# A change to a kernel

A Trainium2 kernel in raw Bass. Each change is traced through the code before it is run; then its result is given, and at the end why.

## The inputs

From the reference program:

~~~python
kernel_name = 'mk_decoder_postln_d4_seqx_r8_b645d0'
~~~

The reference program's inputs, by name, type and shape:

~~~text
x: float32 [4, 512, 128]
ctx_1024: float32 [4, 154, 128]
mask_BxSxS2_ik1: int32 [4, 512, 154]
mask_Bx1xSxS2_bk1: bool [4, 1, 512, 154]
L0_attn_Wq: float32 [128, 128]
L0_attn_bq: float32 [128]
L0_attn_Wk: float32 [128, 128]
L0_attn_bk: float32 [128]
L0_attn_Wv: float32 [128, 128]
L0_attn_bv: float32 [128]
L0_attn_Wo: float32 [128, 128]
L0_attn_bo: float32 [128]
L0_xattn_Wq: float32 [128, 128]
L0_xattn_bq: float32 [128]
L0_xattn_Wk: float32 [128, 128]
L0_xattn_bk: float32 [128]
L0_xattn_Wv: float32 [128, 128]
L0_xattn_bv: float32 [128]
L0_xattn_gamma: float32 [128]
L0_xattn_beta: float32 [128]
L0_ffn_w1_w: float32 [512, 128]
L0_ffn_w1_s: float32 [512]
L0_ffn_w2_w: float32 [512, 128]
L0_ffn_w2_s: float32 [512]
L0_ffn_h1_w: float32 [512, 512]
L0_ffn_h1_s: float32 [512]
L0_ffn_h2_w: float32 [512, 512]
L0_ffn_h2_s: float32 [512]
L0_ffn_w3_w: float32 [128, 512]
L0_ffn_w3_s: float32 [128]
L1_attn_W_in: float32 [128, 512]
L1_attn_conv_w: float32 [256, 4]
L1_attn_conv_b: float32 [256]
L1_attn_W_x: float32 [256, 40]
L1_attn_W_dt: float32 [8, 256]
L1_attn_b_dt: float32 [256]
L1_attn_A_log: float32 [256, 16]
L1_attn_D: float32 [256]
L1_attn_W_out: float32 [256, 128]
L1_xattn_Wq: float32 [128, 128]
L1_xattn_bq: float32 [128]
L1_xattn_Wk: float32 [128, 128]
L1_xattn_bk: float32 [128]
L1_xattn_Wv: float32 [128, 128]
L1_xattn_bv: float32 [128]
L1_xattn_Wo: float32 [128, 128]
L1_xattn_bo: float32 [128]
L1_ffn_w_q: float32 [128, 512]
L1_ffn_w_k: float32 [128, 512]
L1_ffn_w_gate: float32 [128, 64]
L1_ffn_value_experts: float32 [8, 8, 128, 64]
L1_ffn_output_experts: float32 [8, 8, 64, 128]
L2_attn_w_q: float32 [128, 1024]
L2_attn_w_kv: float32 [128, 1024]
L2_attn_w_o: float32 [1024, 128]
L2_attn_k_weights: float32 [1, 16, 1, 64]
L2_xattn_Wq: float32 [128, 128]
L2_xattn_bq: float32 [128]
L2_xattn_Wk: float32 [128, 128]
L2_xattn_bk: float32 [128]
L2_xattn_Wv: float32 [128, 128]
L2_xattn_bv: float32 [128]
L2_xattn_Wo: float32 [128, 128]
L2_xattn_bo: float32 [128]
L2_ffn_dw_kernel: float32 [128, 1, 3]
L2_ffn_dw_bias: float32 [128]
L2_ffn_pw_w: float32 [128, 128]
L2_ffn_pw_b: float32 [128]
L2_ffn_router_w: float32 [8, 128]
L2_ffn_router_b: float32 [8]
L2_ffn_expert_w: float32 [8, 128, 128]
L2_ffn_expert_b: float32 [8, 128]
L2_ffn_out_w: float32 [128, 128]
L2_ffn_out_b: float32 [128]
L2_ffn_norm_w: float32 [128]
L2_ffn_ff_down_w: float32 [32, 128]
L2_ffn_ff_down_b: float32 [32]
L2_ffn_ff_up_w: float32 [128, 32]
L2_ffn_ff_up_b: float32 [128]
L3_attn_W_down: float32 [128, 128]
L3_attn_tokeys: float32 [16, 8, 8]
L3_attn_toqueries: float32 [16, 8, 8]
L3_attn_tovalues: float32 [16, 8, 8]
L3_attn_W_unify: float32 [128, 128]
L3_attn_b_unify: float32 [128]
L3_xattn_Wq: float32 [128, 128]
L3_xattn_Wk: float32 [128, 128]
L3_xattn_Wv: float32 [128, 128]
L3_xattn_Wo: float32 [128, 128]
L3_ffn_shared_gate: float32 [128, 352]
L3_ffn_shared_up: float32 [128, 352]
L3_ffn_shared_down: float32 [352, 128]
L3_ffn_routed_gate: float32 [7, 128, 352]
L3_ffn_routed_up: float32 [7, 128, 352]
L3_ffn_routed_down: float32 [7, 352, 128]
L3_ffn_Wr: float32 [128, 7]
L3_ffn_routing_bias: float32 [7]
~~~

## The kernel

This version passes the check below. Parts that the changes do not touch are left out, as marked.

~~~python
from contextlib import ExitStack, contextmanager
import numpy as np
import concourse.bass as bass
from concourse import mybir
F32 = mybir.dt.float32
BF16 = mybir.dt.bfloat16
I32 = mybir.dt.int32
U8 = mybir.dt.uint8
ACT = mybir.ActivationFunctionType
ALU = mybir.AluOpType
AX = mybir.AxisListType
P = 128
BATCH, SEQ, CTX, D = 4, 512, 154, 128
NT = SEQ // P
KT2 = CTX // 2
H, DH = 16, 8
PARTS = 3
TERMS = PARTS * PARTS
ROWS = TERMS * DH
# ... lines 20 to 140 left out
        chain(eng.tensor_copy(parts[:, 0, :], full))
        chain(eng.tensor_tensor(full, full, parts[:, 0, :], ALU.subtract))
    if last:
        chain(eng.tensor_copy(parts[:, 1, :], full))
        eng.tensor_tensor(parts[:, 2, :], full, parts[:, 1, :], ALU.subtract).then_inc(done, 1)
def self_attention(k, name, scale, biased=True):
    nc, ps = k.nc, k.ps
    G, NG, NK = 4, 4, NT
    PER_BATCH = NG * NK
    QUADS = BATCH * PER_BATCH
    LEAD = 7
    HH = H // 2
    S_RING, T_BANK, T_RING, Z_BANK, A_BANK, B_BANK = 2, 2, 3, 5, 6, 7
    SRC_AT, Q_AT, K_AT, V_AT, STACK_AT = -26, -22, -20, -2, -16
    TURN_AT, ZT_AT, ZNT_AT, Y_AT, XT_AT = -3, 5, 18, 19, 22
# ... lines 156 to 162 stand in the diff
    def group_at(J, at):
        n, r = divmod(J - at, NK)
        return n if r == 0 and 0 <= n < BATCH * NG else None
    def half_at(J, at):
        n, r = divmod(J - at, PER_BATCH // 2)
        return n if r == 0 and 0 <= n < 2 * BATCH else None
    with ExitStack() as ctx:
        def sb(n, shape, dt=F32):
            return ctx.enter_context(nc.sbuf_tensor(f"{name}_{n}", shape, dt))
        qs = sb("qs", [P, HALVES, HH, SEQ], BF16)
        ks = k.stream[:, 0:HALVES * HH * SEQ // 2].bitcast(BF16).rearrange("p (n h t) -> p n h t", n=HALVES, h=HH)
        v = sb("v", [P, 2, NK, H, VW])
        probs = sb("probs", [P, PB, G, SEQ])
        z = sb("z", [P, NG, SEQ])
        src = sb("src", [P, 2, SEQ])
        turned = sb("turned", [P, 2, SEQ])
        qf = sb("qf", [P, SEQ])
        kf = sb("kf", [P, SEQ])
        qp = sb("qp", [P, PARTS, SEQ], BF16)
        kp = sb("kp", [P, PARTS, SEQ], BF16)
        negmax = sb("negmax", [P, 4, NT, G])
        rest = sb("rest", [P, NT, G])
        mparts = sb("mparts", [P, 2, NT, PARTS, G], BF16)
        mt = sb("mt", [PARTS * G, 2, SEQ], BF16)
        inv = sb("inv", [P, NT, G, 1])
        zn = sb("zn", [P, NT, H, DH])
# ... lines 189 to 202 stand in the diff
                def take(bank, sem, n):
                    if reader[bank]:
                        pe.wait_ge(*reader[bank])
                    reader[bank] = (s[sem], n)
                def project_src(b):
                    take(A_BANK, "src_sin" if rotated else "src_ready", b + 1)
                    pe.matmul(ps[:, A_BANK, :], w(k, name, "rot" if rotated else "down"), k.xTs[:, b, :], start=True,
                              stop=True).then_inc(s["src_proj"], 1)
                def project_q(b):
                    pe.wait_ge(s["src_ready"], b + 1)
                    take(A_BANK, "q_sb", b + 1)
                    pe.matmul(ps[:, A_BANK, :], w(k, name, "wq"), src[:, b % 2, :], start=True, stop=True
                              ).then_inc(s["q_proj"], 1)
                def project_k(b):
                    take(A_BANK, "k_sb", b + 1)
                    pe.matmul(ps[:, A_BANK, :], w(k, name, "wk"), src[:, b % 2, :], start=True, stop=True
                              ).then_inc(s["k_proj"], 1)
                def project_v(b):
                    take(A_BANK, "v_sb", b + 1)
                    for t in range(NK):
                        last = pe.matmul(ps[:, A_BANK, t * D:(t + 1) * D], src[:, b % 2, t * P:(t + 1) * P],
                                         w(k, name, "wv"), start=True, stop=True)
                    last.then_inc(s["v_proj"], 1)
                def scores(J, a):
# ... lines 227 to 233 stand in the diff
                              start=True, stop=True).then_inc(s["scores"], 1)
                def turn_maxima(n):
                    pe.wait_ge(s["split"], n + 1)
                    take(A_BANK, "mt_sb", n + 1)
                    for t in range(NT):
                        last = pe.transpose(mt_ps[0:PARTS * G, t * P:(t + 1) * P],
                                            mparts[:, n % 2, t, :, :].rearrange("p a b -> p (a b)"), wb(k, "ident"))
                    last.then_inc(s["mt_ready"], 1)
                def scores_turned(J, a):
                    n, t, i = J // NK, J % NK, G * J + a
                    buf, h = n // 2 % HALVES, G * (n % 2) + a
                    if t == 0 and a == 0:
                        pe.wait_ge(s[f"mt_row_{n % 2}"], 16 * (n // 2 + 1))
                    if i >= T_RING:
                        pe.wait_ge(s["exped"], i - T_RING + 1)
                    pe.matmul(ps[:, T_BANK + i % T_RING, :], ks[:, buf, h, t * P:(t + 1) * P], qs[:, buf, h, :], start=True,
# ... lines 250 to 290 left out
                for J in range(FIRST, LAST):
# ... lines 292 to 304 left out
                    if batch_at(J, Q_AT) is not None:
                        project_q(batch_at(J, Q_AT))
# ... lines 307 to 317 left out
            def _(act):
# ... lines 319 to 335 left out
                def copy_q(b):
                    act.wait_ge(s["q_proj"], b + 1)
                    if b == 1:
                        act.wait_ge(s["first_parts"], 1)
                    if b >= 2:
                        act.wait_ge(s["q_parts"], b - 1)
                    act.activation(qf[:, :], ps[:, A_BANK, :], ACT.Identity, bias=w(k, name, "bq") if biased else 0.0
                                   ).then_inc(s["q_sb"], 1)
                def copy_k(b):
                    act.wait_ge(s["k_proj"], b + 1)
                    if b == 1:
                        act.wait_ge(s["first_parts"], 2)
                    if b >= 2:
                        act.wait_ge(s["k_parts"], b - 1)
                    act.activation(kf[:, :], ps[:, A_BANK, :], ACT.Identity, bias=w(k, name, "bk") if biased else 0.0
                                   ).then_inc(s["k_sb"], 1)
                def copy_z(n):
                    act.wait_ge(s["weighed"], NK * (n + 1))
                    if n >= NG:
                        act.wait_ge(s["zt_ready"], n - NG + 1)
                    act.copy(z[:, n % NG, :], ps[:, Z_BANK, :]).then_inc(s["z_out"], 1)
                def copy_zn(b):
                    act.wait_ge(s["znT_ready"], b + 1)
                    if b:
                        act.wait_ge(s["y_ready"], b)
                    act.copy(out_t[:, :], ps[:, B_BANK, :]).then_inc(s["znT_sb"], 1)
                def copy_x(b):
# ... lines 363 to 376 stand in the diff
                            exponentials(J, a)
                        if a == 0:
                            if group_at(J, TURN_AT + 1) is not None:
                                copy_maxima(group_at(J, TURN_AT + 1))
                            if batch_at(J, SRC_AT + 1) is not None and not rotated:
                                copy_src(batch_at(J, SRC_AT + 1))
                            if batch_at(J, Q_AT + 1) is not None:
                                copy_q(batch_at(J, Q_AT + 1))
                            if batch_at(J, K_AT + 1) is not None:
                                copy_k(batch_at(J, K_AT + 1))
                            if batch_at(J, ZNT_AT + 1) is not None:
                                copy_zn(batch_at(J, ZNT_AT + 1))
                            if batch_at(J, XT_AT + 1) is not None:
                                copy_x(batch_at(J, XT_AT + 1))
                    if group_at(J, ZT_AT - 1) is not None:
                        copy_z(group_at(J, ZT_AT - 1))
            @block.gpsimd
            def _(pool):
                chain = Chain(pool, s["pool_chain"])
                def clear(n):
                    pool.memset(qs[64:P, n].rearrange("p h t -> p (h t)").bitcast(F32), 0.0).then_inc(s["q_cleared"], 1)
                    pool.memset(ks[64:P, n].rearrange("p h t -> p (h t)").bitcast(F32), TWO_ONES).then_inc(s["k_cleared"], 1)
                    pool.wait_ge(s["q_cleared"], n + 1)
                    pool.wait_ge(s["k_cleared"], n + 1)
                def turn_src(b):
                    pool.tensor_tensor(turned[:, 0, :], k.xTs[:, b, :], w(k, name, "cos"), ALU.mult).then_inc(s["src_cos"], 1)
                    pool.wait_ge(s["src_cos"], b + 1)
                def add_src(b):
                    pool.wait_ge(s["src_sin"], b + 1)
                    if b >= 2:
                        pool.wait_ge(s["v_proj"], b - 1)
                    pool.tensor_tensor(src[:, b % 2, :], turned[:, 0, :], turned[:, 1, :], ALU.add).then_inc(s["src_ready"], 1)
                    pool.wait_ge(s["src_ready"], b + 1)
                def rstd(n):
                    pool.wait_ge(s["var_ready"], n)
                    pool.tensor_scalar(k.vareps[:, :], k.mv[:, :, 1], EPS, None, ALU.add).then_inc(s["eps_added"], 1)
                    pool.wait_ge(s["eps_added"], n)
                    pool.tensor_tensor(k.rstd[:, :], k.vareps[:, :], k.minus_half, ALU.pow).then_inc(s["rstd_ready"], 1)
                    pool.wait_ge(s["rstd_ready"], n)
# ... lines 416 to 430 stand in the diff
                    if batch_at(J, Y_AT + 1) is not None:
                        rstd(batch_at(J, Y_AT + 1) + 1)
                    if batch_at(J, SRC_AT) is not None and rotated:
                        turn_src(batch_at(J, SRC_AT))
                    if batch_at(J, SRC_AT + 1) is not None and rotated:
                        add_src(batch_at(J, SRC_AT + 1))
                    if batch_at(J, SRC_AT + 2) == 0:
                        for n in range(HALVES):
                            clear(n)
                    if batch_at(J, Q_AT + 1):
                        q_parts(batch_at(J, Q_AT + 1), True)
                    if batch_at(J, Q_AT + 2):
                        q_parts(batch_at(J, Q_AT + 2), False)
                    if batch_at(J, K_AT + 1):
                        k_parts(batch_at(J, K_AT + 1))
            @block.vector
            def _(dve):
# ... lines 448 to 463 left out
                def pad_v():
                    chain(dve.memset(v[:, :, :, :, :], 0.0))
                    chain(dve.memset(v[:, :, :, :, DH:DH + 1], 1.0))
                def values(b):
                    dve.wait_ge(s["v_proj"], b + 1)
                    if b >= 2:
                        dve.wait_ge(s["weighed"], PER_BATCH * (b - 1))
                    for t in range(NK):
                        out = v[:, b % 2, t, :, 0:DH]
# ... lines 473 to 483 left out
                def normalize(n):
# ... lines 485 to 489 left out
                    chain(dve.reciprocal(inv[:, :, :, :], zq[:, :, :, DH:DH + 1]))
                    dve.tensor_tensor(zn[:, :, g * G:(g + 1) * G, :], zq[:, :, :, 0:DH],
                                      inv[:, :, :, :].to_broadcast([P, NT, G, DH]), ALU.mult).then_inc(s["zn_ready"], 1)
# ... lines 493 to 511 left out
                for J in range(FIRST, LAST):
                    if batch_at(J, Q_AT + 1) == 0:
                        dve.wait_ge(s["q_sb"], 1)
                        split_parts(dve, chain, qf[:, :], qp, True, True, s["first_parts"])
                    if batch_at(J, K_AT + 1) == 0:
                        dve.wait_ge(s["k_sb"], 1)
                        split_parts(dve, chain, kf[:, :], kp, True, True, s["first_parts"])
# ... lines 519 to 525 left out
                    if group_at(J, ZT_AT + 1) is not None:
                        normalize(group_at(J, ZT_AT + 1))
                    for a in range(G):
                        if 0 <= J + LEAD < QUADS:
                            maxima(J, a)
                        if batch_at(J, Y_AT + 1) is not None and a == 1:
                            add_out(batch_at(J, Y_AT + 1))
                        if batch_at(J, Y_AT + 2) is not None and a == 1:
                            b = batch_at(J, Y_AT + 2)
                            scaled(k.xs[:, b], b + 1).then_inc(s["x_ready"], 1)
            @block.sync
            def _(sp):
                def put_maxima(n):
                    sp.wait_ge(s["mt_sb"], n + 1)
                    sp.dma_start(qs[ROWS:ROWS + PARTS, n // 2 % HALVES, n % 2 * G:(n % 2 + 1) * G, :], mt[:, n % 2, :]
# ... lines 541 to 557 stand in the diff
                        sp.dma_start(qs[DH * c:DH * (c + 1), buf, :, :], qp[parts_of(n), c, :]
# ... lines 559 to 572 stand in the diff
                        sp.dma_start(qs[ROWS:ROWS + PARTS, buf, :, :], qs[96:96 + PARTS, buf, :, :]
                                     ).then_inc(s[f"turned_{n % HALVES}"], 16)
                    for to, at, rows_ in ((N, DH, 2 * DH), (N + 2 * DH, 0, DH), (2 * N, 2 * DH, DH), (2 * N + DH, 0, 2 * DH)):
# ... lines 576 to 584 stand in the diff
                        sp.dma_start(ks[to:to + N, buf, :, :], ks[0:N, buf, :, :]).then_inc(s[f"turned_{n % HALVES}"], 16)
# ... lines 586 to 598 stand in the diff
def cross_attention(k, name, scale, biased=True, masks=None, scrambled=False):
    nc, ps = k.nc, k.ps
    G, NG, NK, KV = 4, 4, 2, KT2
    PER_BATCH = NG * NK
    QUADS = BATCH * PER_BATCH
    LEAD = 5
    HH = H // 2
    S_RING, T_BANK, T_RING, Z_BANK, A_BANK, B_BANK = 2, 2, 3, 5, 6, 7
# ... lines 607 to 613 stand in the diff
        return b if r == 0 and 0 <= b < BATCH else None
    def group_at(J, at):
        n, r = divmod(J - at, NK)
        return n if r == 0 and 0 <= n < BATCH * NG else None
    def half_at(J, at):
        n, r = divmod(J - at, PER_BATCH // 2)
        return n if r == 0 and 0 <= n < 2 * BATCH else None
    with ExitStack() as ctx:
        def sb(n, shape, dt=F32):
            return ctx.enter_context(nc.sbuf_tensor(f"{name}_{n}", shape, dt))
        qs = sb("qs", [P, 2, H, SEQ], BF16)
        ks = sb("ks", [P, 2, H, CTX], BF16)
        v = sb("v", [P, 2, NK, H, VW])
        probs = sb("probs", [P, PB, G, SEQ])
        z = sb("z", [P, NG, SEQ])
        qf = sb("qf", [P, SEQ])
        kf = sb("kf", [P, CTX])
        qp = sb("qp", [P, 2, PARTS, SEQ], BF16)
        kp = sb("kp", [P, 2, PARTS, CTX], BF16)
# ... lines 633 to 635 left out
        mt = sb("mt", [PARTS * G, 2, SEQ], BF16)
        inv = sb("inv", [P, NT, G, 1])
        zn = sb("zn", [P, NT, H, DH])
        out_t = sb("out_t", [P, SEQ])
        x_bias = k.src[:, :].rearrange("p (t d) -> p t d", t=NT)
        mt_ps = ps[:, A_BANK, :].bitcast(BF16)
        if masks:
            masked = sb("masked", [P, 2, 2, CTX], BF16)
            mask_q = sb("mask_q", [P, 2, NT, CTX], BF16)
            mask_k = sb("mask_k", [KV, 2, NK, SEQ], BF16)
            wide_q = sb("raw_q", [P, masks[0].shape[2]], I32)
            wide_k = sb("raw_k", [KV, masks[1].shape[2]], I32)
            raw_q, raw_k = wide_q[:, :], wide_k[:, :]
            if masks[0].shape[2] != NT * CTX:
                raw_q, raw_k = raw_q.bitcast(U8), raw_k.bitcast(U8)
# ... lines 651 to 664 stand in the diff
                def take(bank, sem, n):
                    if reader[bank]:
                        pe.wait_ge(*reader[bank])
                    reader[bank] = (s[sem], n)
                def project_q(b):
                    take(A_BANK, "q_sb", b + 1)
                    pe.matmul(ps[:, A_BANK, :], w(k, name, "wq"), k.xTs[:, b, :], start=True, stop=True
                              ).then_inc(s["q_proj"], 1)
                def project_k(b):
                    take(A_BANK, "k_sb", b + 1)
                    pe.matmul(ps[:, A_BANK, 0:CTX], w(k, name, "wk"), k.ctxTs[:, b, :], start=True, stop=True
                              ).then_inc(s["k_proj"], 1)
                def project_v(b):
                    take(A_BANK, "v_sb", b + 1)
                    for t in range(NK):
                        last = pe.matmul(ps[0:KV, A_BANK, t * D:(t + 1) * D], k.ctxTs[:, b, t * KV:(t + 1) * KV],
                                         w(k, name, "wv"), start=True, stop=True)
                    last.then_inc(s["v_proj"], 1)
                def scores(J, a):
                    hh, u, i = 2 * (J + LEAD) + a // 2, a % 2, 4 * (J + LEAD) + a
# ... lines 685 to 691 stand in the diff
                        qt = 2 * u + p
                        last = pe.matmul(ps[:, i % S_RING, 256 * p:256 * p + CTX], qs[:, b % 2, h, qt * P:(qt + 1) * P],
                                         ks[:, b % 2, h, :], start=p == 0, stop=True, skip_group_check=True)
                    last.then_inc(s["scores"], 1)
                def turn_maxima(n):
                    pe.wait_ge(s["split"], n + 1)
                    take(A_BANK, "mt_sb", n + 1)
                    for t in range(NT):
                        last = pe.transpose(mt_ps[0:PARTS * G, t * P:(t + 1) * P],
                                            mparts[:, n % 2, t, :, :].rearrange("p a b -> p (a b)"), wb(k, "ident"))
                    last.then_inc(s["mt_ready"], 1)
                def scores_turned(J, a):
                    n, t, i = J // NK, J % NK, G * J + a
                    b, h = n // NG, G * (n % NG) + a
                    if t == 0 and a == 0:
# ... lines 707 to 712 left out
                    last = pe.matmul(out, ks[:, b % 2, h, t * KV:(t + 1) * KV], qs[:, b % 2, h, :], start=True, stop=not masks)
# ... lines 714 to 755 left out
                for J in range(FIRST, LAST):
# ... lines 757 to 767 left out
                    if batch_at(J, Q_AT) is not None:
                        project_q(batch_at(J, Q_AT))
# ... lines 770 to 780 left out
            def _(act):
# ... lines 782 to 793 left out
                def copy_q(b):
                    act.wait_ge(s["q_proj"], b + 1)
                    if b == 1:
                        act.wait_ge(s["first_parts"], 1)
                    if b >= 2:
                        act.wait_ge(s["q_parts"], b - 1)
# ... lines 800 to 805 left out
                def copy_k(b):
                    act.wait_ge(s["k_proj"], b + 1)
                    if b == 1:
                        act.wait_ge(s["first_parts"], 2)
                    if b >= 2:
                        act.wait_ge(s["k_parts"], b - 1)
                    act.activation(kf[:, :], ps[:, A_BANK, 0:CTX], ACT.Identity, bias=w(k, name, "bk") if biased else 0.0
                                   ).then_inc(s["k_sb"], 1)
                def copy_z(n):
                    act.wait_ge(s["weighed"], NK * (n + 1))
                    if n >= NG:
                        act.wait_ge(s["zt_ready"], n - NG + 1)
                    act.copy(z[:, n % NG, :], ps[:, Z_BANK, :]).then_inc(s["z_out"], 1)
                def copy_zn(b):
                    act.wait_ge(s["znT_ready"], b + 1)
                    if b:
                        act.wait_ge(s["y_ready"], b)
                    act.copy(out_t[:, :], ps[:, B_BANK, :]).then_inc(s["znT_sb"], 1)
                def copy_x(b):
# ... lines 825 to 836 stand in the diff
                    for a in range(G):
                        if 0 <= J < QUADS:
                            exponentials(J, a)
                        if a == 0:
                            if group_at(J, TURN_AT + 1) is not None:
                                copy_maxima(group_at(J, TURN_AT + 1))
                            if batch_at(J, Q_AT + 1) is not None:
                                copy_q(batch_at(J, Q_AT + 1))
                            if batch_at(J, K_AT + 1) is not None:
                                copy_k(batch_at(J, K_AT + 1))
                            if batch_at(J, ZNT_AT + 1) is not None and not scrambled:
                                copy_zn(batch_at(J, ZNT_AT + 1))
                            if batch_at(J, XT_AT + 1) is not None:
                                copy_x(batch_at(J, XT_AT + 1))
                    if group_at(J, ZT_AT - 1) is not None:
                        copy_z(group_at(J, ZT_AT - 1))
            @block.gpsimd
            def _(pool):
                chain = Chain(pool, s["pool_chain"])
                for n in range(4):
                    buf, heads = n // 2, slice(HH * (n % 2), HH * (n % 2) + HH)
                    pool.memset(qs[64:P, buf, heads].rearrange("p h t -> p (h t)").bitcast(F32), 0.0).then_inc(s["q_cleared"], 1)
                    if n < 2:
                        pool.memset(ks[64:P, n].rearrange("p h t -> p (h t)").bitcast(F32), TWO_ONES).then_inc(s["k_cleared"], 1)
                pool.wait_ge(s["k_cleared"], 2)
                pool.wait_ge(s["q_cleared"], 4)
                def rstd(n):
                    pool.wait_ge(s["var_ready"], n)
                    pool.tensor_scalar(k.vareps[:, :], k.mv[:, :, 1], EPS, None, ALU.add).then_inc(s["eps_added"], 1)
                    pool.wait_ge(s["eps_added"], n)
                    pool.tensor_tensor(k.rstd[:, :], k.vareps[:, :], k.minus_half, ALU.pow).then_inc(s["rstd_ready"], 1)
                    pool.wait_ge(s["rstd_ready"], n)
                def q_parts(b, first):
                    if first:
# ... lines 871 to 877 stand in the diff
                def k_parts(b):
                    pool.wait_ge(s["k_sb"], b + 1)
                    split_parts(pool, chain, kf[:, :], kp[:, b % 2], True, True, s["k_parts"])
                    pool.wait_ge(s["k_parts"], b)
                def add_bias(b):
                    if b:
                        pool.wait_ge(s["y_read"], b)
                    pool.tensor_tensor(x_bias[:, :, :], k.xs[:, b], w(k, name, "bo").unsqueeze(1).to_broadcast([P, NT, D]),
                                       ALU.add).then_inc(s["biased"], 1)
                    pool.wait_ge(s["biased"], b + 1)
                for J in range(FIRST, LAST):
                    if batch_at(J, ZT_AT) is not None and c_bias:
                        add_bias(batch_at(J, ZT_AT))
                    if scrambled:
                        if batch_at(J, Y_AT) is not None:
# ... lines 893 to 897 left out
                    if batch_at(J, Q_AT + 1):
                        q_parts(batch_at(J, Q_AT + 1), True)
                    if batch_at(J, Q_AT + 2):
                        q_parts(batch_at(J, Q_AT + 2), False)
                    if batch_at(J, K_AT + 1):
                        k_parts(batch_at(J, K_AT + 1))
            @block.vector
            def _(dve):
# ... lines 906 to 931 left out
                def pad_v():
                    chain(dve.memset(v[:, :, :, :, :], 0.0))
                    chain(dve.memset(v[0:KV, :, :, :, DH:DH + 1], 1.0))
                def values(b):
                    dve.wait_ge(s["v_proj"], b + 1)
                    if b >= 2:
                        dve.wait_ge(s["weighed"], PER_BATCH * (b - 1))
                    for t in range(NK):
                        out = v[0:KV, b % 2, t, :, 0:DH]
# ... lines 941 to 946 left out
                def mask(b, which):
                    if which == "mask_q":
                        dve.wait_ge(s["masks_in"], 32 * (b + 1))
                    if b >= 2:
                        dve.wait_ge(s["scores" if which == "mask_q" else "scoresT"], 4 * PER_BATCH * (b - 1))
                    out, raw = (mask_q[:, b % 2], raw_q) if which == "mask_q" else (mask_k[:, b % 2], raw_k)
                    dve.tensor_scalar(out, raw, 0.0, MASKED, masks[2], ALU.mult).then_inc(s[which], 1)
                def normalize(n):
# ... lines 955 to 959 left out
                    chain(dve.reciprocal(inv[:, :, :, :], zq[:, :, :, DH:DH + 1]))
                    dve.tensor_tensor(zn[:, :, g * G:(g + 1) * G, :], zq[:, :, :, 0:DH],
                                      inv[:, :, :, :].to_broadcast([P, NT, G, DH]), ALU.mult).then_inc(s["zn_ready"], 1)
# ... lines 963 to 1004 left out
                for J in range(FIRST, LAST):
                    if batch_at(J, Q_AT + 1) == 0:
                        dve.wait_ge(s["q_sb"], 1)
                        split_parts(dve, chain, qf[:, :], qp[:, 0], True, True, s["first_parts"])
                    if batch_at(J, K_AT + 1) == 0:
                        dve.wait_ge(s["k_sb"], 1)
                        split_parts(dve, chain, kf[:, :], kp[:, 0], True, True, s["first_parts"])
# ... lines 1012 to 1038 left out
                            scaled(k.xs[:, b], 2 * b + 2 if scrambled else b + 1).then_inc(s["x_ready"], 1)
            @block.sync
            def _(sp):
                def put_maxima(n):
                    b, g = n // NG, n % NG
                    sp.wait_ge(s["mt_sb"], n + 1)
                    sp.dma_start(qs[ROWS:ROWS + PARTS, b % 2, g * G:(g + 1) * G, :], mt[:, n % 2, :]
                                 ).then_inc(s[f"mt_row_{n % 2}"], 16)
                def masks_in(b):
                    if b:
                        sp.wait_ge(s["mask_q"], b)
                        sp.wait_ge(s["mask_k"], b)
                    sp.dma_start(wide_q[:, :], masks[0][b]).then_inc(s["masks_in"], 16)
                    sp.dma_start(wide_k[:, :], masks[1][b]).then_inc(s["masks_in"], 16)
                def heads_of(n):
# ... lines 1054 to 1066 stand in the diff
                    if n >= 4:
                        sp.wait_ge(s["scoresT"], HALF_UNITS * (n - 3))
                    for c in range(PARTS):
                        sp.dma_start(qs[DH * c:DH * (c + 1), buf, heads, :], qp[parts_of(n), buf, c, :]
# ... lines 1071 to 1084 stand in the diff
                        sp.dma_start(qs[ROWS:ROWS + PARTS, buf, heads, :], qs[96:96 + PARTS, buf, heads, :]
                                     ).then_inc(s[f"turned_{n % 4}"], 16)
                    for to, at, rows_ in ((N, DH, 2 * DH), (N + 2 * DH, 0, DH), (2 * N, 2 * DH, DH), (2 * N + DH, 0, 2 * DH)):
                        sp.dma_start(qs[to:to + rows_, buf, heads, :], qs[at:at + rows_, buf, heads, :]
                                     ).then_inc(s[f"turned_{n % 4}"], 16)
# ... lines 1090 to 1096 stand in the diff
                        sp.dma_start(ks[to:to + N, buf, heads, :], ks[0:N, buf, heads, :]).then_inc(s[f"turned_{n % 4}"], 16)
                for J in range(FIRST, LAST):
                    if group_at(J, TURN_AT + 1) is not None:
# ... lines 1100 to 1112 stand in the diff
def residual(k, dve, chain, s, b, y, read=None):
    ins = dve.tensor_tensor(k.resid[:, :, :], y, k.xs[:, b], ALU.add)
    if read:
        ins.then_inc(s[read], 1)
        dve.wait_ge(s[read], b + 1)
    else:
        chain(ins)
    statistics(k, dve, chain, s)
def statistics(k, dve, chain, s):
    for t in range(NT):
        last = dve.bn_stats(k.stats[:, t, :], k.resid[:, t, :])
    chain(last)
    for t in range(NT):
        last = dve.bn_aggr(k.mv[:, t, :], k.stats[:, t, :])
    last.then_inc(s["var_ready"], 1)
# ... lines 1128 to 1267 left out
def mamba(k):
    nc, ps = k.nc, k.ps
    name, J, N, R = "L1m", 2, 16, 8
    TAPS, RING, C_RING, B_RING, LEAD = 4, 6, 3, 3, 2
    ROWS3 = PARTS * 2 * N
    ALL = BATCH * N
# ... lines 1274 to 1277 left out
    FIRST, LAST = XI_AT, (BATCH - 1) * N + LAST_AT
# ... lines 1279 to 1282 left out
    def batch_at(S, at):
        b, r = divmod(S - at, N)
        return b if r == 0 and 0 <= b < BATCH else None
    with ExitStack() as ctx:
# ... lines 1287 to 1293 left out
        aneg = sb("aneg", [P, J * N])
# ... lines 1295 to 1307 left out
        with phase(k, "chain", "pool_chain", "xi_ready", "xi_sb", "padded", "taps_ready", "conv_ready", "xc_sb", "xd_ready",
# ... lines 1309 to 1313 left out
            def _(pe):
# ... lines 1315 to 1319 left out
                def spread_b(i):
                    b, n = i // N, i % N
# ... lines 1322 to 1327 left out
                def spread_c(i):
                    b, n = i // N, i % N
                    if i >= C_RING:
                        pe.wait_ge(s["hc_ready"], J * (i - C_RING + 1))
                    pe.matmul(ps[:, C_BANK + i % C_RING, :],
                              wb(k, "stacked", ROWS3)[:, N + n:N + n + 1].to_broadcast([ROWS3, P]), bc[:, b % 2, :],
                              start=True, stop=True).then_inc(s["c_ready"], 1)
                def sums(i):
                    n = i % N
                    for j in range(J):
                        pe.wait_ge(s["hc_ready"], J * i + j + 1)
                        if n == 0 and j == 0 and i:
                            pe.wait_ge(s["y_in"], i // N)
                        pe.matmul(ps[:, SUM_BANK + j, :], k.ident, hc[:, (J * i + j) % RING, :], start=n == 0, stop=n == N - 1
# ... lines 1342 to 1413 left out
            def _(act):
# ... lines 1415 to 1451 left out
                def decay(i):
                    b, n = i // N, i % N
# ... lines 1454 to 1457 left out
                    for j in range(J):
# ... lines 1459 to 1461 left out
                        act.activation(da[:, m % RING, :], delta[:, b % 2, j, :], ACT.Exp, scale=aneg[:, j * N + n:j * N + n + 1]
# ... lines 1463 to 1490 left out
            def _(pool):
# ... lines 1492 to 1499 left out
                def split_bc(b):
                    pool.wait_ge(s["bc_sb"], b + 1)
                    out = bc[:, b % 2, :]
                    if b >= 2:
                        pool.wait_ge(s["c_ready"], N * (b - 1))
# ... lines 1505 to 1511 left out
                def step_sizes(b):
                    pool.wait_ge(s["v_ready"], b + 1)
                    if b >= 2:
                        pool.wait_ge(s["da_ready"], J * N * (b - 1))
# ... lines 1516 to 1520 left out
                def inputs(i):
                    b = i // N
# ... lines 1523 to 1542 left out
            def _(dve):
# ... lines 1544 to 1571 left out
                def outputs(b):
                    dve.wait_ge(s["summed"], J * N * (b + 1))
# ... lines 1574 to 1617 left out
def expert_attention(k, stream_loaded):
# ... lines 1619 to 1622 left out
    G, LOOK, MAKE, OUT = 2, 2, 3, 4
# ... lines 1624 to 1647 left out
    with ExitStack() as ctx:
# ... lines 1649 to 1676 left out
        with phase(k, "chain", "pool_chain", "cleared", "logits", "gates", "picked_b", "pT_ready", "pT_sb", "pT_out",
# ... lines 1678 to 1862 left out
            def _(pool):
# ... lines 1864 to 1882 left out
                def add_up(R, a):
# ... lines 1884 to 1886 left out
                    p, to = probs[:, R % 2, a], total[:, R % 2, a]
                    pool.tensor_copy(to[:, 0:P], p[:, 0:P])
                    last = pool.tensor_tensor(to[:, P:], p[:, P:SEQ], p[:, OFF[1]:OFF[2]], ALU.add)
                    for t in range(2, NT):
                        chain(last)
                        last = pool.tensor_tensor(to[:, t * P:], to[:, t * P:], p[:, OFF[t]:OFF[t + 1]], ALU.add)
# ... lines 1893 to 2052 left out
def shared_kv_attention(k):
# ... lines 2054 to 2057 left out
    G, LOOK, MAKE = 2, 3, 4
# ... lines 2059 to 2066 left out
    with ExitStack() as ctx:
# ... lines 2068 to 2085 left out
        with phase(k, "chain", "pool_chain", "cleared", "q_ready", "k_ready", "v_ready", "q_sb", "k_sb", "v_sb", "scores",
# ... lines 2087 to 2211 left out
            def _(pool):
# ... lines 2213 to 2231 left out
                def add_up(R, a):
# ... lines 2233 to 2235 left out
                    p, to = probs[:, R % 2, a], total[:, R % 2, a]
                    pool.tensor_copy(to[:, 0:P], p[:, 0, 0:P])
                    last = pool.tensor_tensor(to[:, P:], p[:, 0, P:], p[:, 1, P:], ALU.add)
                    for t in range(2, NT):
                        chain(last)
                        last = pool.tensor_tensor(to[:, t * P:], to[:, t * P:], p[:, t, t * P:], ALU.add)
# ... lines 2242 to 2837 left out
def build(nc, xin, xTin, ctxT, m1q, m1k, m3q, m3k, wres, wstr0, wstr1, wstr3, bc, out):
    k = Kernel()
    k.nc = nc
    with ExitStack() as ctx:
# ... lines 2842 to 2902 left out
        R8 = DH ** -0.5
# ... lines 2904 to 2950 left out
def by_half_and_dim(m):
    return m.reshape(m.shape[0], 2, H // 2, DH).transpose(0, 1, 3, 2).reshape(m.shape[0], H * DH)
# ... lines 2953 to 3085 left out
~~~

## The check

Each version is built for the chip and then run in the instruction-level simulator with its race detector on. The run must end, and the outputs must be finite and agree with the reference within bounds. A version can fail by a data race, a semaphore race, a deadlock, NaN or inf, wrong values, a read of memory that it has not written, or a refusal by the build. The simulator fills memory that was never written with NaN and refuses most reads of bytes that still belong to an earlier tile.

## Change 1, to the kernel above

~~~diff
--- before.py
+++ after.py
@@ -156,7 +156,7 @@
     FIRST, LAST = SRC_AT, (BATCH - 1) * PER_BATCH + XT_AT + 2
     TURNED, HALF_UNITS = 6 * 16, G * PER_BATCH // 2
     rotated = name == "L0a"
-    HALVES, FIRST_ROWS = 3, 2 * PARTS * PARTS * 16
+    HALVES = 3
     def batch_at(J, at):
         b, r = divmod(J - at, PER_BATCH)
         return b if r == 0 and 0 <= b < BATCH else None
@@ -189,14 +189,10 @@
         out_t = sb("out_t", [P, SEQ])
         mt_ps = ps[:, A_BANK, :].bitcast(BF16)
         with phase(k, "chain", "pool_chain", "q_proj", "k_proj", "v_proj", "q_sb", "k_sb", "v_sb", "first_parts",
-                   "q_parts", "k_parts", "q_stacked", "k_stacked", "turned_0", "turned_1", "turned_2", "first_rows", "q_cleared", "k_cleared",
+                   "q_parts", "k_parts", "q_stacked", "k_stacked", "turned_0", "turned_1", "turned_2", "q_cleared", "k_cleared",
                    "src_proj", "src_cos", "src_sin", "src_ready", "scores", "maxed", "split", "mt_ready", "mt_sb", "mt_row_0", "mt_row_1",
                    "scoresT", "exped", "weighed", "z_out", "zt_ready", "zn_ready", "znT_ready", "znT_sb", "y_ready",
                    "y_read", "var_ready", "eps_added", "rstd_ready", "x_ready", "xT_ready", "xT_sb") as (block, s):
-            def rows_in(n):
-                if n == 0:
-                    return s["first_rows"], FIRST_ROWS
-                return s[f"turned_{n % HALVES}"], TURNED * (n // HALVES + (n % HALVES > 0)) + 16 * (n // HALVES)
             @block.tensor
             def _(pe):
                 reader = {A_BANK: None, B_BANK: None}
@@ -227,7 +223,7 @@
                     hh, i = J + LEAD, 4 * (J + LEAD) + a
                     n, h = hh // HH, hh % HH
                     if h == 0 and a == 0:
-                        pe.wait_ge(*rows_in(n))
+                        pe.wait_ge(s[f"turned_{n % HALVES}"], TURNED + (TURNED + 16) * (n // HALVES))
                     if i >= S_RING:
                         pe.wait_ge(s["maxed"], i - S_RING + 1)
                     pe.matmul(ps[:, i % S_RING, :], qs[:, n % HALVES, h, a * P:(a + 1) * P], ks[:, n % HALVES, h, :],
@@ -363,14 +359,16 @@
                     act.wait_ge(s["xT_ready"], b + 1)
                     act.copy(k.xTs[:, b, :], ps[:, B_BANK, :]).then_inc(s["xT_sb"], 1)
                 def first_k_rows():
+                    N = PARTS * DH
                     act.wait_ge(s["first_parts"], 2)
+                    for c in range(PARTS):
+                        act.dma_start(ks[DH * c:DH * (c + 1), 0, :, :], kp[0:64, c, :]).then_inc(s["k_stacked"], 16)
                     act.wait_ge(s["k_cleared"], 1)
-                    for c in range(PARTS):
-                        for r in range(PARTS):
-                            to = DH * (PARTS * r + c)
-                            act.dma_start(ks[to:to + DH, 0, :, :], kp[0:64, c, :]).then_inc(s["first_rows"], 16)
+                    act.wait_ge(s["k_stacked"], 16 * PARTS)
+                    for to in (N, 2 * N):
+                        act.dma_start(ks[to:to + N, 0, :, :], ks[0:N, 0, :, :]).then_inc(s["turned_0"], 16)
                 for J in range(FIRST, LAST):
-                    if half_at(J, STACK_AT) == 0:
+                    if half_at(J, STACK_AT + 1) == 0:
                         first_k_rows()
                     for a in range(G):
                         if 0 <= J < QUADS:
@@ -416,15 +414,13 @@
                 def q_parts(b, first):
                     if first:
                         pool.wait_ge(s["q_sb"], b + 1)
-                        pool.wait_ge(s["first_rows"], FIRST_ROWS)
-                        pool.wait_ge(s["q_stacked"], 16 * PARTS * (2 * b - 1))
+                        pool.wait_ge(s["q_stacked"], 16 * PARTS * 2 * b)
                     split_parts(pool, chain, qf[:, :], qp, first, not first, s["q_parts"])
                     if not first:
                         pool.wait_ge(s["q_parts"], b)
                 def k_parts(b):
                     pool.wait_ge(s["k_sb"], b + 1)
-                    pool.wait_ge(s["first_rows"], FIRST_ROWS)
-                    pool.wait_ge(s["k_stacked"], 16 * PARTS * (2 * b - 1))
+                    pool.wait_ge(s["k_stacked"], 16 * PARTS * 2 * b)
                     split_parts(pool, chain, kf[:, :], kp, True, True, s["k_parts"])
                     pool.wait_ge(s["k_parts"], b)
                 for J in range(FIRST, LAST):
@@ -541,17 +537,9 @@
                                  ).then_inc(s[f"mt_row_{n % 2}"], 16)
                 def parts_of(n):
                     return slice(64 * (n % 2), 64 * (n % 2) + 64)
-                def first_q_rows():
-                    sp.wait_ge(s["first_parts"], 1)
-                    sp.wait_ge(s["q_cleared"], 1)
-                    for c in range(PARTS):
-                        for r in range(PARTS):
-                            to = DH * (PARTS * r + (c - r) % PARTS)
-                            sp.dma_start(qs[to:to + DH, 0, :, :], qp[parts_of(0), c, :]).then_inc(s["first_rows"], 16)
                 def stack_q(n):
                     b, buf = n // 2, n % HALVES
-                    if b:
-                        sp.wait_ge(s["q_parts"], b)
+                    sp.wait_ge(*((s["first_parts"], 1) if b == 0 else (s["q_parts"], b)))
                     if n >= HALVES:
                         sp.wait_ge(s["scoresT"], HALF_UNITS * (n - HALVES + 1))
                     for c in range(PARTS):
@@ -559,14 +547,15 @@
                                      ).then_inc(s["q_stacked"], 16)
                 def stack_k(n):
                     b, buf = n // 2, n % HALVES
-                    sp.wait_ge(*((s["first_parts"], 2) if b == 0 else (s["k_parts"], b)))
+                    if b:
+                        sp.wait_ge(s["k_parts"], b)
                     for c in range(PARTS):
                         sp.dma_start(ks[DH * c:DH * (c + 1), buf, :, :], kp[parts_of(n), c, :]
                                      ).then_inc(s["k_stacked"], 16)
                 def turn_q(n):
                     buf = n % HALVES
                     N = PARTS * DH
-                    sp.wait_ge(s["q_stacked"], 16 * PARTS * n)
+                    sp.wait_ge(s["q_stacked"], 16 * PARTS * (n + 1))
                     if n < HALVES:
                         sp.wait_ge(s["q_cleared"], n + 1)
                     else:
@@ -576,9 +565,8 @@
                         sp.dma_start(qs[to:to + rows_, buf, :, :], qs[at:at + rows_, buf, :, :]
                                      ).then_inc(s[f"turned_{n % HALVES}"], 16)
                 def turn_k(n):
-                    buf = n % HALVES
-                    N = PARTS * DH
-                    sp.wait_ge(s["k_stacked"], 16 * PARTS * n)
+                    buf, N = n % HALVES, PARTS * DH
+                    sp.wait_ge(s["k_stacked"], 16 * PARTS * (n + 1))
                     if n < HALVES:
                         sp.wait_ge(s["k_cleared"], n + 1)
                     for to in (N, 2 * N):
@@ -586,13 +574,11 @@
                 for J in range(FIRST, LAST):
                     if group_at(J, TURN_AT + 1) is not None:
                         put_maxima(group_at(J, TURN_AT + 1))
-                    if half_at(J, STACK_AT) == 0:
-                        first_q_rows()
-                    if half_at(J, STACK_AT):
+                    if half_at(J, STACK_AT) is not None:
                         stack_q(half_at(J, STACK_AT))
                     if half_at(J, STACK_AT + 1):
                         stack_k(half_at(J, STACK_AT + 1))
-                    if half_at(J, STACK_AT + 3):
+                    if half_at(J, STACK_AT + 3) is not None:
                         turn_q(half_at(J, STACK_AT + 3))
                     if half_at(J, STACK_AT + 4):
                         turn_k(half_at(J, STACK_AT + 4))
@@ -607,7 +593,7 @@
     Q_AT, K_AT, V_AT, MQ_AT, MK_AT = -14, -12, -8, -10, -7
     TURN_AT, ZT_AT, ZNT_AT, Y_AT, XT_AT = -3, 3, 10, 12, 14
     FIRST, LAST = Q_AT, (BATCH - 1) * PER_BATCH + XT_AT + 2
-    TURNED, HALF_UNITS, FIRST_ROWS = 6 * 16, G * PER_BATCH // 2, 2 * PARTS * PARTS * 16
+    TURNED, HALF_UNITS = 6 * 16, G * PER_BATCH // 2
     c_bias = not scrambled and name != "L3x"
     def batch_at(J, at):
         b, r = divmod(J - at, PER_BATCH)
@@ -651,14 +637,10 @@
             raw_q = raw_q.rearrange("p (t k) -> p t k", t=NT)
             raw_k = raw_k.rearrange("p (t q) -> p t q", t=NK)
         with phase(k, "chain", "pool_chain", "q_proj", "k_proj", "v_proj", "q_sb", "k_sb", "v_sb", "first_parts",
-                   "q_parts", "k_parts", "q_stacked", "k_stacked", "turned_0", "turned_1", "turned_2", "turned_3", "first_rows", "q_cleared", "k_cleared",
+                   "q_parts", "k_parts", "q_stacked", "k_stacked", "turned_0", "turned_1", "turned_2", "turned_3", "q_cleared", "k_cleared",
                    "masks_in", "mask_q", "mask_k", "scores", "maxed", "split", "mt_ready", "mt_sb", "mt_row_0", "mt_row_1",
                    "scoresT", "exped", "weighed", "z_out", "zt_ready", "zn_ready", "znT_ready", "znT_sb", "y_ready",
                    "biased", "y_read", "var_ready", "eps_added", "rstd_ready", "x_ready", "xT_ready", "xT_sb") as (block, s):
-            def rows_in(n):
-                if n == 0:
-                    return s["first_rows"], FIRST_ROWS
-                return s[f"turned_{n % 4}"], TURNED * (n // 4 + (n % 4 > 0)) + 16 * (n // 4)
             @block.tensor
             def _(pe):
                 reader = {A_BANK: None, B_BANK: None}
@@ -685,7 +667,7 @@
                     b, h = hh // H, hh % H
                     if h % HH == 0 and u == 0:
                         n = hh // HH
-                        pe.wait_ge(*rows_in(n))
+                        pe.wait_ge(s[f"turned_{n % 4}"], TURNED + (TURNED + 16) * (n // 4))
                     if i >= S_RING:
                         pe.wait_ge(s["maxed"], i - S_RING + 1)
                     for p in range(2):
@@ -825,12 +807,14 @@
                     act.wait_ge(s["xT_ready"], b + 1)
                     act.copy(k.xTs[:, b, :], ps[:, B_BANK, :]).then_inc(s["xT_sb"], 1)
                 def first_k_rows():
+                    N = PARTS * DH
                     act.wait_ge(s["first_parts"], 2)
+                    for c in range(PARTS):
+                        act.dma_start(ks[DH * c:DH * (c + 1), 0, 0:HH, :], kp[0:64, 0, c, :]).then_inc(s["k_stacked"], 16)
                     act.wait_ge(s["k_cleared"], 1)
-                    for c in range(PARTS):
-                        for r in range(PARTS):
-                            to = DH * (PARTS * r + c)
-                            act.dma_start(ks[to:to + DH, 0, 0:HH, :], kp[0:64, 0, c, :]).then_inc(s["first_rows"], 16)
+                    act.wait_ge(s["k_stacked"], 16 * PARTS)
+                    for to in (N, 2 * N):
+                        act.dma_start(ks[to:to + N, 0, 0:HH, :], ks[0:N, 0, 0:HH, :]).then_inc(s["turned_0"], 16)
                 for J in range(FIRST, LAST):
                     if half_at(J, Q_AT + 4) == 0:
                         first_k_rows()
@@ -871,7 +855,7 @@
                         pool.wait_ge(s["q_sb"], b + 1)
                         if b >= 2:
                             for n in range(2 * b - 4, 2 * b - 2):
-                                pool.wait_ge(*rows_in(n))
+                                pool.wait_ge(s[f"turned_{n % 4}"], TURNED + (TURNED + 16) * (n // 4))
                     split_parts(pool, chain, qf[:, :], qp[:, b % 2], first, not first, s["q_parts"])
                     if not first:
                         pool.wait_ge(s["q_parts"], b)
@@ -1054,13 +1038,6 @@
                     return n // 2 % 2, slice(HH * (n % 2), HH * (n % 2) + HH)
                 def parts_of(n):
                     return slice(64 * (n % 2), 64 * (n % 2) + 64)
-                def first_q_rows():
-                    sp.wait_ge(s["first_parts"], 1)
-                    sp.wait_ge(s["q_cleared"], 1)
-                    for c in range(PARTS):
-                        for r in range(PARTS):
-                            to = DH * (PARTS * r + (c - r) % PARTS)
-                            sp.dma_start(qs[to:to + DH, 0, 0:HH, :], qp[parts_of(0), 0, c, :]).then_inc(s["first_rows"], 16)
                 def stack_q(n):
                     b, (buf, heads) = n // 2, heads_of(n)
                     sp.wait_ge(*((s["first_parts"], 1) if b == 0 else (s["q_parts"], b)))
@@ -1071,14 +1048,15 @@
                                      ).then_inc(s["q_stacked"], 16)
                 def stack_k(n):
                     b, (buf, heads) = n // 2, heads_of(n)
-                    sp.wait_ge(*((s["first_parts"], 2) if b == 0 else (s["k_parts"], b)))
+                    if b:
+                        sp.wait_ge(s["k_parts"], b)
                     for c in range(PARTS):
                         sp.dma_start(ks[DH * c:DH * (c + 1), buf, heads, :], kp[parts_of(n), buf, c, :]
                                      ).then_inc(s["k_stacked"], 16)
                 def turn_q(n):
                     buf, heads = heads_of(n)
                     N = PARTS * DH
-                    sp.wait_ge(s["q_stacked"], 16 * PARTS * n)
+                    sp.wait_ge(s["q_stacked"], 16 * PARTS * (n + 1))
                     if n < 4:
                         sp.wait_ge(s["q_cleared"], n + 1)
                     else:
@@ -1090,7 +1068,7 @@
                 def turn_k(n):
                     buf, heads = heads_of(n)
                     N = PARTS * DH
-                    sp.wait_ge(s["k_stacked"], 16 * PARTS * n)
+                    sp.wait_ge(s["k_stacked"], 16 * PARTS * (n + 1))
                     if n == 1:
                         sp.wait_ge(s["k_cleared"], 2)
                     for to in (N, 2 * N):
@@ -1100,13 +1078,11 @@
                         put_maxima(group_at(J, TURN_AT + 1))
                     if masks and batch_at(J, Q_AT) is not None:
                         masks_in(batch_at(J, Q_AT))
-                    if half_at(J, Q_AT + 3) == 0:
-                        first_q_rows()
-                    if half_at(J, Q_AT + 3):
+                    if half_at(J, Q_AT + 3) is not None:
                         stack_q(half_at(J, Q_AT + 3))
                     if half_at(J, Q_AT + 4):
                         stack_k(half_at(J, Q_AT + 4))
-                    if half_at(J, Q_AT + 5):
+                    if half_at(J, Q_AT + 5) is not None:
                         turn_q(half_at(J, Q_AT + 5))
                     if half_at(J, Q_AT + 6):
                         turn_k(half_at(J, Q_AT + 6))
~~~

### Trace

1. Hunks in order.
- Self attention, constants: `FIRST_ROWS` goes; `HALVES = 3` stays.
- Phase list: semaphore `first_rows` and helper `rows_in` go.
- PE `scores`: the wait becomes `turned_{n % HALVES}` at `TURNED + (TURNED + 16) * (n // HALVES)`.
- ACT `first_k_rows`: three DMAs from `kp[0:64]` into `ks` buffer 0 on `k_stacked`, a wait, then two ks-to-ks DMAs on `turned_0`; called at `STACK_AT + 1`, formerly `STACK_AT`.
- Pool `q_parts`, `k_parts`: the waits become `16 * PARTS * 2 * b` on `q_stacked` and `k_stacked`.
- SP: `first_q_rows` goes; `stack_q` and `turn_q` now run for n = 0 too; `stack_k` loses its `first_parts` wait for b = 0; the counts in `turn_q` and `turn_k` become `16 * PARTS * (n + 1)`.
- Cross attention: the same set, with four `turned_*` semaphores, `kp[:, 0]` for batch 0 and `qs`/`ks` head slices.

2. Does the new PE wait match the increments? For n < 3, `turn_q` issues four DMAs, (24, 8, 16), (40, 0, 8), (48, 16, 8), (56, 0, 16), and the k side issues two: 6 × 16 = 96 = `TURNED`. From n = 3 the extra copy of `qs[96:96 + PARTS]` adds 16. For n = 0 the wait is 96; for n = 3 it is 96 + 112 = 208; for n = 7 (buffer 1, third use) it is 96 + 224 = 320. All equal complete totals. On `turned_0` the n = 0 contributions come from SP (64) and ACT (32); 96 needs all six DMAs. This closes on the counts.

3. Do the copied q rows keep the former layout? Formerly part c went to `DH * (PARTS * r + (c - r) % PARTS)`. For r = 1, slots 24, 32, 40 held parts 1, 2, 0. Now rows 24..39 come from 8..23 (parts 1, 2) and 40..47 from 0..7 (part 0). For r = 2, slot 48 gets part 2, and 56..71 get parts 0, 1. The former formula gives 2, 0, 1. Equal. On the k side, rows 24..47 and 48..71 repeat 0..23, also as before.

4. Do the clears come before the copies into rows 64..71? The base writes touch rows 0..23 only, while Pool clears 64..127. `turn_q(0)` waits `q_cleared` ≥ 1 and `first_k_rows` waits `k_cleared` ≥ 1 before their higher rows are written. Closed by those two waits.

5. Do the q sources get a proper producer wait? `stack_q(0)` has `sp.wait_ge(*((s["first_parts"], 1) if b == 0 else (s["q_parts"], b)))`, so q parts exist. `stack_q(1)` has the same wait. `turn_q(0)` waits `q_stacked` ≥ 48 before SP reaches `stack_q(1)`, so that first wait counts only n = 0's DMAs. Reuse of `qp` in batch 1 waits 16 × 3 × 2 = 96, both halves. These close.

6. Do the k sources get one? DVE makes them: at `J = K_AT + 1 = -19` it waits `k_sb` and runs `split_parts(... kf ... kp ... s["first_parts"])`, the second increment, so `kp` is complete at `first_parts` = 2. The value 1 comes from the q split at `Q_AT + 1 = -21`.
ACT's n = 0 read is guarded by `act.wait_ge(s["first_parts"], 2)`.
SP's n = 1 read is `stack_k(1)`. With PER_BATCH 16 halves are 8 apart, so it runs at `J = STACK_AT + 1 + 8 = -7`. Now b = 1 // 2 = 0, and `if b:` skips the only wait. The function goes straight to reading `kp[64:128, c, :]`.

7. Is that read ordered by an earlier SP wait? SP's list from the start:
- J = -16: `stack_q(0)` waits `first_parts` ≥ 1.
- J = -13: `turn_q(0)` waits `q_stacked` ≥ 48 and `q_cleared` ≥ 1.
- J = -8: `stack_q(1)` waits `first_parts` ≥ 1; n < 3 gives no `scoresT` wait.
- J = -7: `stack_k(1)`, no wait.
`put_maxima(0)` comes at J = -2, and `turn_q(1)` and `turn_k(1)` at -5 and -4, all later. `half_at(J, STACK_AT + 4)` at n = 0 is falsy, so `turn_k(0)` does not run on SP either.
`q_stacked` comes from SP's own q DMAs, which follow `first_parts` = 1. `q_cleared` comes from a Pool memset at `SRC_AT + 2` in Pool's program, before any `k_parts`. None carries knowledge of the DVE k split. A wait for `first_parts` ≥ 1 is met before the k split has finished, so the chain does not cover the write.
The J labels give no shared clock: the Trainium skill's overview says the engines have independent instruction streams and synchronize only through semaphores. The finding stands: DVE's write of `kp` and SP's DMA read of `kp[64:128]` are unordered.

8. Is the count on `k_stacked` sound? ACT issues three DMAs (48) and waits `k_stacked` ≥ 16 × 3 = 48. SP's `stack_k(1)` adds another 48 to the same semaphore with no dependence on ACT's wait. A mixture of n = 0 and n = 1 increments can thus reach 48 while part of `ks[0:24]` of buffer 0 is still in flight. The Trainium skill's DMA page warns of this: two DMAs in flight sharing a semaphore can pass a wait before the earlier one has landed. So ACT's copies to rows 24 and 48 are also unprotected, a second fault.

9. Which of the two is met earlier? SP can issue `stack_k(1)` after one q-stacking round trip following `first_parts` = 1. ACT starts its k DMAs only after `first_parts` = 2, and its `k_stacked` wait passes a full DMA completion later, about 2 µs by the DMA page. The unordered `kp` read therefore probably starts before that wait is met. If SP were early enough it would read unwritten `kp`; the four vector operations of the k split probably fit in the q round trip, but nothing guarantees it.

10. Cross attention: `stack_k(1)` runs at `Q_AT + 4 + 4 = -6`, again with b = 0 and no wait. SP before it has only `first_parts` ≥ 1, `q_stacked`, `q_cleared` and, with masks, `mask_q`/`mask_k` only for b > 0. `kp[64:128, 0]` is exposed alike, and `k_stacked` is again shared between ACT and SP.

11. Could a cycle arise? ACT's `first_k_rows` at J = -15 waits on DVE's k split, Pool's clears and its own DMAs. DVE's split needs `k_sb`, issued by ACT at -19, earlier. Pool's clears do not need ACT's later work. No cycle shows.

12. Forecast: counts, layout and clears agree, but removing the `first_parts` ≥ 2 wait from `stack_k` leaves SP's read of `kp[64:128]` unordered with DVE's write on every schedule. That data race ranks first; the `k_stacked` mixing, a semaphore race, is the near alternative.

Verdict before the run: it fails with a data race (chance of passing: 5 in 100).

### Result

The version failed with a data race.

~~~text
RaceCondition: Single-core race (core 0)
READ(L0a_kp) without proper synchronization with prior op WRITE(L0a_kp) which is DVE instruction #6, but this READ is only synchronized with DVE instructions through #5. The current op is SDMA packets on HWDGE queue of SP (qSPDynamicHW) engines 0,1,2,3,4,5,6,7 (#33 on engine 0).
Prior Instruction I-2673 : DVE TensorCopy wait:S[stage_6]>=1 out=[dt.bfloat16@L0a_kp_set:[[1536, 128], [1, 512]]] in=[dt.float32@L0a_kf_set:[[512, 128], [1, 512]]]  update:S[stage_0]++1
Current Instruction I-3520 :  SP DMACopy out=[dt.bfloat16@stream_set+4096:[[17408, 8], [512, 8], [1, 512]]] in=[dt.bfloat16@L0a_kp_set+98304:[[1536, 64], [1, 1], [1, 512]]] queue=qSPDynamicHW mode=Copy oob_is_err=True cce_op=AluOpType.bypass single_packet=False ant_dge_precooked=False  update:S[stage_12]+=16
~~~

## Trying a fix

Steps 6 and 7 found it: offset 98304 = 64 × 1536 is `kp[64:128, 0, :]`, `stream_set+4096` is buffer 1, hence `stack_k(1)`; DVE #6 writes part 0. The repair must restore `first_parts` ≥ 2 and also separate the `k_stacked` counts of step 8, in both attentions.

~~~diff
--- before.py
+++ after.py
@@ -548,6 +548,7 @@
                 def stack_k(n):
                     b, buf = n // 2, n % HALVES
-                    if b:
-                        sp.wait_ge(s["k_parts"], b)
+                    sp.wait_ge(*((s["first_parts"], 2) if b == 0 else (s["k_parts"], b)))
+                    if n == 1:
+                        sp.wait_ge(s["k_stacked"], 16 * PARTS)
                     for c in range(PARTS):
                         sp.dma_start(ks[DH * c:DH * (c + 1), buf, :, :], kp[parts_of(n), c, :]
@@ -1049,6 +1050,7 @@
                 def stack_k(n):
                     b, (buf, heads) = n // 2, heads_of(n)
-                    if b:
-                        sp.wait_ge(s["k_parts"], b)
+                    sp.wait_ge(*((s["first_parts"], 2) if b == 0 else (s["k_parts"], b)))
+                    if n == 1:
+                        sp.wait_ge(s["k_stacked"], 16 * PARTS)
                     for c in range(PARTS):
                         sp.dma_start(ks[DH * c:DH * (c + 1), buf, heads, :], kp[parts_of(n), buf, c, :]
~~~

SP now reads `kp` only after both first splits. Its wait for 48 on `k_stacked` can be met only by ACT's three DMAs, so SP's increments follow those that ACT's wait counts, and `turn_k(1)` still waits for 96. ACT's first rows need nothing from SP's later work, so no cycle shows. The left-out lines and a further hidden ordering fault remain the risk, a small one. Chance of passing: 88 in 100.

The patched version passed the check.

The run confirms that the restored `first_parts` wait and the added `k_stacked` wait pass together in both `stack_k` functions; neither hunk was run alone, and the patched version was not run on a chip. It cures the fault and keeps the change. At n = 1 the `first_parts` wait adds no order, since ACT issues the DMAs that raise `k_stacked` after its own wait for 2. Given up is the overlap of ACT's three copies with SP's; a semaphore of ACT's own would keep it.

## Why change 1 failed

The deciding rule is in the Trainium skill's overview: engines synchronize only through semaphores, so a DMA read needs a wait that follows its producer. Before the change, `sp.wait_ge(*((s["first_parts"], 2) if b == 0 else (s["k_parts"], b)))` in `stack_k` gave it. A chip is exposed too: a late split lets SP copy unwritten or half-written `kp` into `ks`. How often that would happen was not run.

The trace in hindsight. The forecast was right. Step 7 decided it by listing SP's waits and finding none for the k split.

Step 10 goes too far where it calls all of cross attention "exposed alike": `mask_q`/`mask_k` are indeed waited for "only for b > 0", but that does not rule them out as cover. With PER_BATCH 8, `masks_in(1)` also falls at J = -6 and stands before `stack_k(1)` in SP's loop, so masked phases first wait for `mask_q` ≥ 1 and `mask_k` ≥ 1. The DVE calls are left out, so whether these waits cover the k split is likely a matter of `MQ_AT` and `MK_AT`. Unmasked phases stay exposed.

Step 1's "the same set" is too wide for cross attention: there `first_k_rows` keeps its place at `Q_AT + 4`, Pool's `k_parts` is unchanged, and Pool's `q_parts` only trades `rows_in(n)` for the `turned_*` count.

Step 9 guesses at timing. Step 8's mixed `k_stacked` count is real in the code, but no run brought it to a message. In the patched version SP's increments at n = 1 come after the 48 that ACT's wait counts, so an increment that ACT's wait did not count is ordered after those it did, and the mixing is gone in both attentions.

To carry over. When the first half of a job runs on another queue behind a wait of its own, check the second half before dropping the wait there. Here n = 1 still has b = 0, so its read must be ordered after the same producer, by its own wait or through another wait that follows that producer. Where both halves raise one semaphore, an increment of the second half that the other queue's wait does not count must be ordered after that wait or after the increments which it counts.
